# A change to a kernel

A Trainium2 kernel in raw Bass. Each change is traced through the code before it is run; then its result is given, and at the end why.

## The inputs

From the reference program:

~~~python
kernel_name = 'mk_gnn_resnorm_d2_gnn_r8_b2e21c'
~~~

The reference program's inputs, by name, type and shape:

~~~text
x: float32 [12500, 128]
src: int32 [212500]
dst: int32 [212500]
edge_type_8: int32 [212500]
edge_weight: float32 [212500]
L0_gnn_W_msg: float32 [128, 128]
L0_gnn_b_msg: float32 [128]
L0_gnn_W_out: float32 [128, 128]
L0_gnn_b_out: float32 [128]
L1_gnn_w1: float32 [8, 128, 128]
L1_gnn_sl1: float32 [128, 128]
L1_gnn_b1: float32 [128]
L1_gnn_w2: float32 [8, 128, 128]
L1_gnn_sl2: float32 [128, 128]
L1_gnn_b2: float32 [128]
~~~

## The kernel

This version passes the check below. Parts that the changes do not touch are left out, as marked.

~~~python
from contextlib import ExitStack
import concourse.bass as bass
from concourse import mybir
P = 128
F32 = mybir.dt.float32
I32 = mybir.dt.int32
ALU = mybir.AluOpType
ACT = mybir.ActivationFunctionType
AX = mybir.AxisListType.X
UNROLL = 4
RING = 2 * UNROLL
TPG = 8
HALF = TPG // 2
GROUP = TPG * P
ROWS = 104
NO_NODE = float(1 << 20)
LN_EPS = 1e-5
class Block:
    def __init__(self, b, first, u, ring=UNROLL, early=0):
        self.b = b
        self.n = b + first
        self.u = u % ring
        self.early = early
class At:
    def __init__(self, s, u):
        self.s = s
        self.u = u
        self.static = isinstance(s, int)
    def block(self, behind, count, first=0):
        if self.static and not 0 <= self.s + self.u - behind < count:
            return None
        return Block(self.s + (self.u - behind), first, self.u - behind)
    def group(self, q, per_step, count, first=0):
        g = self.s * per_step + (self.u * per_step + q)
        if self.static and not 0 <= g < count:
            return None
        return Block(g, first, self.u * per_step + q, RING)
def pipeline(eng, emit, steps, full):
    lo = -(-(full[0] + UNROLL) // UNROLL)
    hi = max(full[1] // UNROLL, lo)
    for s in range(lo * UNROLL):
        emit(At(s - s % UNROLL, s % UNROLL))
    if hi > lo:
        with eng.Fori(lo, hi) as i:
            for u in range(UNROLL):
                emit(At(i * UNROLL, u))
    for s in range(hi * UNROLL, steps):
        emit(At(s - s % UNROLL, s % UNROLL))
def need(eng, sem, value):
    if isinstance(value, int) and value <= 0:
        return
    eng.wait_ge(sem, value)
def build(nc, x, src, dst, edge_type, edge_weight, W_msg, b_msg, W_out, b_out,
          w1, sl1, b1, w2, sl2, b2, out):
    N, D = x.shape
    E = src.shape[0]
    R = w1.shape[0]
    assert D == P
    BLOCKS = -(-N // P)
    NP = BLOCKS * P
    TAIL = N - (BLOCKS - 1) * P
    GROUPS = -(-(-(-E // GROUP)) // RING) * RING
    EXTRA = -(-BLOCKS // RING) * RING
    SLOTS = -(-(GROUPS + EXTRA) // ROWS) * ROWS
    CHUNKS = SLOTS // ROWS
    assert GROUPS == 2 * ROWS and UNROLL % 2 == 0
    LAG = -(-(GROUPS // 2 * P - N) // P) + 1
    PAIR = RING // UNROLL
    RD = R * D
    H = RD // 2
    ctx = ExitStack()
    with ctx:
        def sb(name, shape, dt=F32):
            return ctx.enter_context(nc.sbuf_tensor(name, shape, dt))
        def sem(name):
            return ctx.enter_context(nc.semaphore(name))
        def ring_sems(name, n):
            return [sem(f"{name}{i}") for i in range(n)]
        msg_table = nc.dram_tensor("msg_table", (N, D), F32, kind="Internal").ap()
        rel_tables = [nc.dram_tensor(f"rel_table{i}", (NP * R, D), F32, kind="Internal").ap()
                      for i in range(2)]
        x1_dram = nc.dram_tensor("x1_dram", (NP, D), F32, kind="Internal").ap()
        agg = sb("agg", [P, NP + P])
        msg_index = sb("msg_index", [P, SLOTS, TPG], I32)
        rel_index = sb("rel_index", [P, SLOTS, TPG], I32)
# ... lines 86 to 88 left out
        unfit_sb = sb("unfit_sb", [1, 1], I32)
        ident = sb("ident", [P, P])
        columns = sb("columns", [P, P])
        ones = sb("ones", [P, P])
        eps = sb("eps", [P, 1])
        wm = sb("wm", [P, D])
        wo = sb("wo", [P, D])
        bo = sb("bo", [1, D])
        bm = sb("bm", [P, D])
        wr = [sb(f"wr{i}", [P, RD]) for i in range(2)]
        ws = [sb(f"ws{i}", [P, D]) for i in range(2)]
        br = [sb(f"br{i}", [P, 1]) for i in range(2)]
        index = sb("index", [P, UNROLL, PAIR * TPG], I32)
        rows = sb("rows", [P, RING, TPG, D])
        onehot = sb("onehot", [P, 2, TPG, P])
        xin = sb("xin", [P, UNROLL, D])
        sums = sb("sums", [P, 2, P])
        y = sb("y", [P, 2, D])
        stats = sb("stats", [P, 2, 6])
        mv = sb("mv", [P, 2, 2])
        std = sb("std", [P, 2, 1])
        rstd = sb("rstd", [P, 2, 1])
        normed = sb("normed", [P, UNROLL, D])
        feat = sb("feat", [P, 2, P])
        tab = sb("tab", [P, UNROLL, RD])
        spare = rows[:, RING // 2:RING, :, :].rearrange("p u t d -> p u (t d)")
        raws = [[sb(f"raw0_{a}", [P, GROUP], F32 if a == "weight" else I32)
                 for a in ("src", "dst", "type", "weight")],
                [spare[:, k, :].bitcast(I32) for k in range(3)] + [spare[:, 3, :]]]
        raw = raws[0]
# ... lines 119 to 123 left out
        before = sb("before", [P, P])
        quads = rows[0:ROWS, 0:RING // 2, :, :].rearrange("p u t (n f) -> p (u t n) f", f=4)
        sorted_dram = nc.dram_tensor("sorted_edges", (SLOTS * GROUP, 4), F32,
                                     kind="Internal").ap()
        member = sb("member", [P, BLOCKS])
        fill = sb("fill", [P, BLOCKS])
        fill_int = sb("fill_int", [P, BLOCKS], I32)
        rank = sb("rank", [P, BLOCKS])
        slot = sb("slot", [P, 1], I32)
        slot_f = sb("slot_f", [P, 1])
        quad = sb("quad", [P, 4])
        bank = [ctx.enter_context(nc.psum_tensor(f"bank{i}", [P, 512], F32)) for i in range(8)]
        ps_tab = [bank[0], bank[1]]
        ps_edge = [bank[2], bank[3]]
        ps_a = bank[4]
        ps_t = [bank[6], bank[7]]
        ps_sheet = [bank[4], bank[5]]
        ps_columns = bank[5][:, 0:P]
        ps_bm = bank[5][:, P:P + D]
        s_const = sem("s_const")
        s_w = sem("s_w")
        s_raw = [ring_sems(f"s_raw{c}", 4) for c in range(2)]
        class LayoutSems:
            def __init__(self, name):
                self.clear = sem(f"{name}_clear")
                self.dve = sem(f"{name}_dve")
                self.flt = sem(f"{name}_flt")
                self.tr = sem(f"{name}_tr")
                self.te = sem(f"{name}_te")
                self.low = sem(f"{name}_low")
                self.cnt = sem(f"{name}_cnt")
                self.flag = sem(f"{name}_flag")
# ... lines 156 to 167 left out
        class NodeSems:
            def __init__(self, name, ln=False, table=False):
                if ln or not table or name == "msg":
                    self.xin = ring_sems(f"{name}_xin", UNROLL)
                    self.xuse = sem(f"{name}_xuse")
                if ln:
                    self.sums = sem(f"{name}_sums")
                    self.a = sem(f"{name}_a")
                    self.bn = sem(f"{name}_bn")
                    self.mv = sem(f"{name}_mv")
                    self.std = sem(f"{name}_std")
                    self.rstd = sem(f"{name}_rstd")
                    self.norm = sem(f"{name}_norm")
                    self.nst = ring_sems(f"{name}_nst", UNROLL)
                if table:
                    self.t = sem(f"{name}_t")
                    self.feat = sem(f"{name}_feat")
                    self.prod = sem(f"{name}_prod")
                    self.tabd = sem(f"{name}_tabd")
                    self.taba = sem(f"{name}_taba")
                    self.agg = sem(f"{name}_agg")
                    self.tst = ring_sems(f"{name}_tst", UNROLL)
        msg_sems = NodeSems("msg", table=True)
        node_sems = [NodeSems("n0", ln=True, table=True), NodeSems("n1", table=True),
                     NodeSems("n2", ln=True)]
        s_cut = sem("s_cut")
        s_pool_turn = sem("s_pool_turn")
# ... lines 195 to 197 left out
        class EdgeSems:
            def __init__(self, name):
                self.index = sem(f"{name}_index")
                self.rows = [ring_sems(f"{name}_rows{k}", 2) for k in range(RING)]
                self.hot = sem(f"{name}_hot")
                self.scaled = sem(f"{name}_scaled")
                self.relu = sem(f"{name}_relu")
                self.prod = sem(f"{name}_prod")
                self.added = sem(f"{name}_added")
        edge_main = EdgeSems("e")
        s_early = ring_sems("s_early", RING)
        s_turned = sem("s_turned")
        s_feat = sem("s_feat")
# ... lines 211 to 213 left out
        IN_ORDER = 2
        LOADS = [1, 3]
        BATCHES = 8
# ... lines 217 to 232 left out
        def load_sorted(eng):
            for c in range(CHUNKS):
                need(eng, lay2.tr, BATCHES * c)
                eng.dma_start(quads, sorted_dram[c * ROWS * GROUP:(c + 1) * ROWS * GROUP, :]
                              .rearrange("(p n) f -> p n f", p=ROWS)).then_inc(s_quads, 16)
        def dve_layout(sems, chunks, sorted_edges):
            link = [0]
            def linked(ins):
                ins.then_inc(sems.dve, 1)
                link[0] += 1
                nc.vector.wait_ge(sems.dve, link[0])
# ... lines 244 to 248 left out
            for c in range(chunks):
# ... lines 250 to 274 left out
                nc.vector.scalar_tensor_tensor(out=f_rel, in0=e_src, scalar=float(R), in1=e_type,
                                               op0=ALU.mult, op1=ALU.add).then_inc(sems.flt, 1)
            nc.vector.wait_ge(sems.low, 1)
            ins = nc.vector.tensor_copy(base_row[0:1, 0:chunks * ROWS],
# ... lines 279 to 318 left out
        def act_layout(sems, chunks):
            batch = 0
            for c in range(chunks):
                for a in (msg_index, place, rel_index, weight):
                    for h in range(2):
                        nc.scalar.wait_ge(sems.tr, batch + 1)
                        nc.scalar.activation(
                            a[:, c * ROWS:(c + 1) * ROWS, h * HALF:(h + 1) * HALF],
                            bank[batch % 8][:, 0:HALF * ROWS].rearrange("p (j g) -> p g j",
                                                                        j=HALF),
                            ACT.Copy).then_inc(sems.te, 1)
                        batch += 1
            nc.scalar.wait_ge(sems.te, batch)
        EP = max(d for d in range(1, P + 1) if E % d == 0)
        TILES = E // EP
        PARTS = -(-TILES // GROUP)
        while TILES % PARTS:
            PARTS += 1
        PT = TILES // PARTS
# ... lines 338 to 356 left out
            def linked(ins):
                ins.then_inc(s_link, 1)
                links[0] += 1
                v.wait_ge(s_link, links[0])
# ... lines 361 to 390 left out
                    def then(ins):
                        ins.then_inc(s_link, 1)
                        step[0] += 1
                        v.wait_ge(s_link, t * each + (first + step[0]))
# ... lines 395 to 418 left out
        def pe_sort():
            p = nc.tensor
            for n in range(2 * PARTS):
# ... lines 422 to 429 left out
                with p.Fori(0, PT) as t:
# ... lines 431 to 433 left out
                    p.matmul(bank[1][:, 0:BLOCKS], ones[0:EP, :], member[0:EP, :],
                             start=True, stop=True).then_inc(s_ranked, 1)
        def pool_sort():
            g = nc.gpsimd
            for u in range(EARLY):
                g.wait_ge(s_early[u], 16 * TPG)
            g.sem_inc(s_drained, 1)
            g.wait_ge(s_blanked, 16 * CHUNKS)
            with g.Fori(0, TILES) as t:
                g.wait_ge(s_quad, t + 1)
                pass_waits(g, s_pool_turn)
                g.indirect_dma_start(sorted_dram,
                                     bass.IndirectOffsetOnAxis(ap=slot[0:EP, :], axis=0),
                                     quad[0:EP, :], None).then_inc(s_dealt, 16)
        def pass_waits(eng, sem):
            eng.sem_inc(sem, 1)
        def rows_in(st):
            return TAIL if isinstance(st.b, int) and st.b == BLOCKS - 1 else P
        def span(st, n=P):
            if isinstance(st.b, int):
                return slice(st.b * P, st.b * P + n)
            return bass.ds(st.b * P, n)
        def loaded(st):
            return (st.n - st.u + UNROLL) * (16 // UNROLL)
        IDX_LEAD = 3
        EARLY = RING
        def group_cols(a, st, lead):
            return a[:, at_index(st.b + lead), :]
        def at_index(b, size=1):
            return slice(b, b + size) if isinstance(b, int) else bass.ds(b, size)
        def gathered(st):
            return (st.n - st.u + RING * (1 - st.early)) * (16 * HALF // RING)
        def act_index(layer, sems, step, lead, first):
            table_index = msg_index if layer == 0 else rel_index
            for q in range(PAIR):
                k = step.u * PAIR + q
                last = Block(step.b * PAIR + (q - RING), first, k, RING)
                if isinstance(last.n, int) and last.n < 0:
                    continue
                for h in range(2):
                    nc.scalar.wait_ge(sems.rows[k][h], gathered(last))
            nc.scalar.activation(
                index[:, step.u, :],
                table_index[:, at_index(step.b * PAIR + lead, PAIR), :].rearrange(
                    "p g t -> p (g t)"), ACT.Copy).then_inc(sems.index, 1)
        def act_relu(layer, sems, st):
            if layer:
                return
            for h in range(2):
                nc.scalar.wait_ge(sems.scaled, st.n * 2 + (h + 1))
                v = rows[:, st.u, h * HALF:(h + 1) * HALF, :]
                nc.scalar.activation(v, v, ACT.Relu).then_inc(sems.relu, 1)
        def pool_gather(layer, sems, st, step):
            table = msg_table if layer == 0 else rel_tables[layer - 1]
            q = st.u % PAIR
            if q == 0:
                nc.gpsimd.wait_ge(sems.index, step.n + 1)
            need(nc.gpsimd, sems.prod, st.n - RING + 1)
            pass_waits(nc.gpsimd, s_pool_turn)
            for t in range(TPG):
                nc.gpsimd.indirect_dma_start(
                    rows[:, st.u, t, :], None, table,
                    bass.IndirectOffsetOnAxis(
                        ap=index[:, step.u, q * TPG + t:q * TPG + t + 1], axis=0)
                ).then_inc(sems.rows[st.u][t // HALF], 16)
        def static_gather(layer, g):
            u = g % RING
            table, table_index = ((rel_tables[layer - 1], rel_index) if layer else
                                  (x if g < EARLY else msg_table, msg_index))
            n = layer * GROUPS + g
            need(nc.gpsimd, edge_main.prod, n - RING + 1)
            pass_waits(nc.gpsimd, s_pool_turn)
            for t in range(TPG):
                nc.gpsimd.indirect_dma_start(
                    rows[:, u, t, :], None, table,
                    bass.IndirectOffsetOnAxis(ap=table_index[:, g, t:t + 1], axis=0)
                ).then_inc(s_early[u] if n < EARLY else edge_main.rows[u][t // HALF], 16)
        def early_gathers():
            nc.gpsimd.wait_ge(lay.te, 2)
            for g in range(EARLY):
                if g == RING // 2:
                    nc.gpsimd.wait_ge(lay.te, BATCHES * IN_ORDER)
                    nc.gpsimd.wait_ge(lay.flag, 1)
                static_gather(0, g)
        def pe_convert(g):
# ... lines 519 to 527 left out
            for h in range(2):
# ... lines 529 to 531 left out
                for j in range(HALF):
                    ins = nc.tensor.matmul(ps_tab[h][:, j * D:(j + 1) * D],
                                           sheet_feat[:, h, j * P:(j + 1) * P], wm[:, :],
                                           start=True, stop=True)
                ins.then_inc(s_product, 1)
        def act_convert(g):
            for h in range(2):
                i = 2 * g + h
                nc.scalar.wait_ge(s_turned, i + 1)
                need(nc.scalar, s_product, i - 1)
                nc.scalar.activation(sheet_feat[:, h, :], ps_t[h][:, :], ACT.Copy
                                     ).then_inc(s_feat, 1)
        def dve_group(layer, sems, st, lead):
            k = st.u % 2
            need(nc.vector, sems.prod, st.n - 1)
            nc.vector.tensor_tensor(
                out=onehot[:, k, :, :],
                in0=ps_columns.unsqueeze(1).to_broadcast([P, TPG, P]),
                in1=group_cols(place, st, lead).rearrange("p o t -> p (o t)").unsqueeze(2)
                .to_broadcast([P, TPG, P]),
                op=ALU.is_equal).then_inc(sems.hot, 1)
            if layer == 0:
                w = group_cols(weight, st, lead)
                convert = st.early and st.b < EARLY
                for h in range(2):
                    if convert:
                        nc.vector.wait_ge(s_product, st.b * 2 + (h + 1))
                    else:
                        nc.vector.wait_ge(sems.rows[st.u][h], gathered(st))
                    for j in range(HALF):
                        t = h * HALF + j
                        product = ps_tab[h][:, j * D:(j + 1) * D]
                        ins = nc.vector.scalar_tensor_tensor(
                            out=rows[:, st.u, t, :],
                            in0=product if convert else rows[:, st.u, t, :],
                            scalar=w[:, 0, t:t + 1],
                            in1=bm[:, :] if convert else ps_bm, op0=ALU.mult, op1=ALU.add)
                    ins.then_inc(sems.scaled, 1)
        def dve_add(sems, st, lead):
            k = st.u % 2
            base = nc.vector.value_load(base_row[0:1, at_index(st.b + lead)], min_val=0,
                                        max_val=N)
            nc.vector.wait_ge(sems.prod, st.n + 1)
            need(nc.vector, sems.added, st.n)
            window = agg[:, bass.ds(base, P)]
            nc.vector.tensor_tensor(out=window, in0=window, in1=ps_edge[k][:, 0:P],
                                    op=ALU.add).then_inc(sems.added, 1)
        def pe_group(layer, sems, st):
            k = st.u % 2
            nc.tensor.wait_ge(sems.hot, st.n + 1)
            need(nc.tensor, sems.added, st.n - 1)
            for h in range(2):
                if layer == 0:
                    nc.tensor.wait_ge(sems.relu, st.n * 2 + (h + 1))
                else:
                    nc.tensor.wait_ge(sems.rows[st.u][h], gathered(st))
                for j in range(HALF):
                    t = h * HALF + j
                    ins = nc.tensor.matmul(ps_edge[k][:, 0:P], rows[:, st.u, t, :],
                                           onehot[:, k, t, :], start=t == 0, stop=t == TPG - 1)
            ins.then_inc(sems.prod, 1)
        def edge_step(eng, layer, sems, at, groups, lead, first):
            steps = groups // PAIR
            if eng is nc.scalar:
                if at.static and at.s + at.u == 0:
                    for s in range(IDX_LEAD):
                        act_index(layer, sems, Block(s, first // PAIR, s), lead, first)
# ... lines 599 to 601 left out
            for q in range(PAIR):
# ... lines 603 to 605 left out
                        dve_group(layer, sems, st, lead)
                    last = at.group(q - 1, PAIR, groups, first)
                    if last is not None:
                        dve_add(sems, last, lead)
                elif st is not None:
                    if eng is nc.scalar:
                        act_relu(layer, sems, st)
                    elif eng is nc.gpsimd:
                        pool_gather(layer, sems, st, at.block(0, steps, first // PAIR))
                    elif eng is nc.tensor:
                        pe_group(layer, sems, st)
        def edge_loop(eng, layer, sems, groups, lead, first):
            steps = groups // PAIR
            pipeline(eng, lambda at: edge_step(eng, layer, sems, at, groups, lead, first),
                     steps + (eng is nc.vector), (1, steps - IDX_LEAD))
        QUAD = 4
        SHEET = QUAD * P
        SHEETS = -(-N // SHEET)
        CUT = (N - (SHEETS - 1) * SHEET) // QUAD
# ... lines 625 to 628 left out
        ZERO = -(-(NP + P) // SHEETS)
        def parts(st):
            return CUT if isinstance(st.b, int) and st.b == SHEETS - 1 else P
        def move_sheet(eng, st, slot, dram, load, semaphores):
            r = parts(st)
            runs = [(0, r)] if r % 16 == 0 else [(0, r // 16 * 16), (r // 16 * 16, r)]
            for n, (p0, p1) in enumerate(runs):
                if p0 == p1:
                    continue
                far = dram[at_index(st.b * SHEET + p0 * QUAD, (p1 - p0) * QUAD), :].rearrange(
                    "(p u) d -> p (u d)", u=QUAD)
                side = slot[p0:p1, st.u, :]
                to, of = (side, far) if load else (far, side)
                eng.dma_start(to, of).then_inc(semaphores[st.u] if n == 0 else s_cut, 16)
        def load_sheet(eng, st):
            need(eng, msg_sems.xuse, st.n - UNROLL + 1)
            move_sheet(eng, st, sheet_in, x, True, msg_sems.xin)
        def message_table(eng):
            s = msg_sems
            def emit(at):
                st = at.block(0, SHEETS)
                if eng is nc.sync and st is not None:
                    eng.wait_ge(s.tabd, st.n + 1)
                    move_sheet(eng, st, sheet_out, msg_table, False, s.tst)
                    ahead = at.block(-UNROLL, SHEETS)
                    if ahead is not None:
                        load_sheet(eng, ahead)
                if eng is nc.tensor and st is not None:
                    r = parts(st)
                    eng.wait_ge(s.xin[st.u], loaded(st))
                    if r % 16:
                        eng.wait_ge(s_cut, 16)
                    need(eng, s.feat, st.n - 1)
                    for u in range(QUAD):
                        ins = eng.transpose(ps_t[st.u % 2][:, u * P:u * P + r],
                                            sheet_in[0:r, st.u, u * D:(u + 1) * D],
                                            ident[0:r, 0:r])
                    ins.then_inc(s.xuse, 1)
                if eng is nc.scalar and st is not None:
                    eng.wait_ge(s.xuse, st.n + 1)
                    need(eng, s.prod, st.n - 1)
                    w = slice(0, parts(st))
                    to, of = (a.rearrange("p (u n) -> p u n", u=QUAD)[:, :, w]
                              for a in (sheet_feat[:, st.u % 2, :], ps_t[st.u % 2][:, :]))
                    eng.activation(to, of, ACT.Copy).then_inc(s.feat, 1)
                    piece = agg[:, st.b * ZERO:min((st.b + 1) * ZERO, NP + P)]
                    eng.activation(piece, ones[:, 0:1].to_broadcast([P, piece.shape[1]]), ACT.Copy,
                                   scale=0.0).then_inc(s_zero, 1)
                if eng is nc.vector and st is not None:
                    r = parts(st)
                    eng.wait_ge(s.prod, st.n + 1)
                    need(eng, s.tst[st.u], loaded(st) - 16)
                    eng.tensor_copy(sheet_out[0:r, st.u, :], ps_sheet[st.u % 2][0:r, :]
                                    ).then_inc(s.tabd, 1)
                st = at.block(1, SHEETS)
                if eng is nc.tensor and st is not None:
                    r = parts(st)
                    eng.wait_ge(s.feat, st.n + 1)
                    need(eng, s.tabd, st.n - 1)
                    for u in range(QUAD):
                        ins = eng.matmul(ps_sheet[st.u % 2][0:r, u * D:(u + 1) * D],
                                         sheet_feat[:, st.u % 2, u * P:u * P + r], wm[:, :],
                                         start=True, stop=True)
                    ins.then_inc(s.prod, 1)
            for n in range(SHEETS + (eng is nc.tensor)):
                emit(At(n - n % UNROLL, n % UNROLL))
        PRODUCTS = (3, 0)
        LAST_STAGE = (4, 1, 2)
        LOAD_AHEAD = 2
        def act_nodes(layer, stage):
            sems = node_sems[layer]
            st = stage(PRODUCTS[layer] + 1) if layer < 2 else None
            if st is not None:
                k = st.u % 2
                nc.scalar.wait_ge(sems.prod, st.n + 1)
                need(nc.scalar, sems.tst[st.u], loaded(st) - 16)
                nc.scalar.activation(tab[:, st.u, H:RD], ps_tab[1][:, :], ACT.Copy
                                     ).then_inc(sems.taba, 1)
                nc.scalar.activation(agg[:, span(st)], ps_t[k][:, P:2 * P], ACT.Identity,
                                     bias=br[layer][:, :]).then_inc(sems.agg, 1)
            st = stage(0)
            if st is not None:
                k = st.u % 2
                if layer == 1:
                    need(nc.scalar, sems.prod, st.n - 1)
                    nc.scalar.activation(feat[:, k, :], agg[:, span(st)], ACT.Relu
                                         ).then_inc(sems.feat, 1)
                else:
                    need(nc.scalar, sems.a, st.n - 1)
                    nc.scalar.activation(sums[:, k, :], agg[:, span(st)],
                                         ACT.Copy if layer == 0 else ACT.Relu
                                         ).then_inc(sems.sums, 1)
            st = stage(3) if layer == 0 else None
            if st is not None:
                k = st.u % 2
                nc.scalar.wait_ge(sems.t, st.n + 1)
                need(nc.scalar, sems.prod, st.n - 1)
                nc.scalar.activation(feat[:, k, :], ps_t[k][:, 0:P], ACT.Copy
                                     ).then_inc(sems.feat, 1)
            st = stage(1)
            if st is not None and layer != 1:
                k = st.u % 2
                nc.scalar.wait_ge(sems.mv, st.n + 1)
                need(nc.scalar, sems.rstd, st.n - 1)
                nc.scalar.activation(std[:, k, :], mv[:, k, 1:2], ACT.Sqrt, bias=eps[:, :]
                                     ).then_inc(sems.std, 1)
        def pe_nodes(layer, stage):
            sems = node_sems[layer]
            st = stage(0) if layer != 1 else None
            if st is not None:
                k = st.u % 2
                nc.tensor.wait_ge(sems.sums, st.n + 1)
                need(nc.tensor, sems.xuse, st.n)
                if layer == 0:
                    nc.tensor.matmul(ps_a[:, 0:D], sums[:, k, :], wo[:, :], start=True,
                                     stop=False)
                    ins = nc.tensor.matmul(ps_a[:, 0:D], ones[0:1, :], bo[0:1, :],
                                           start=False, stop=True)
                else:
                    ins = nc.tensor.transpose(ps_a[:, 0:D], sums[:, k, :], ident[:, :])
                ins.then_inc(sems.a, 1)
            st = stage(2) if layer == 0 else None
            if st is not None:
                k = st.u % 2
                nc.tensor.wait_ge(sems.norm, st.n + 1)
                need(nc.tensor, sems.feat, st.n - 1)
                need(nc.tensor, sems.agg, st.n - 1)
                nc.tensor.transpose(ps_t[k][:, 0:P], normed[:, st.u, :], ident[:, :]
                                    ).then_inc(sems.t, 1)
            st = stage(PRODUCTS[layer]) if layer < 2 else None
            if st is not None:
                k = st.u % 2
                nc.tensor.wait_ge(sems.feat, st.n + 1)
                need(nc.tensor, sems.tabd, st.n)
                need(nc.tensor, sems.agg, st.n)
                for h in range(2):
                    nc.tensor.matmul(ps_tab[h][:, :], feat[:, k, :],
                                     wr[layer][:, h * H:(h + 1) * H], start=True, stop=True)
                nc.tensor.matmul(ps_t[k][:, P:2 * P], ws[layer][:, :], feat[:, k, :],
                                 start=True, stop=True).then_inc(sems.prod, 1)
        def dve_nodes(layer, stage):
            sems = node_sems[layer]
            st = stage(PRODUCTS[layer] + 1) if layer < 2 else None
            if st is not None:
                nc.vector.wait_ge(sems.prod, st.n + 1)
                need(nc.vector, sems.tst[st.u], loaded(st) - 16)
                nc.vector.tensor_copy(tab[:, st.u, 0:H], ps_tab[0][:, :]).then_inc(sems.tabd, 1)
            st = stage(2) if layer != 1 else None
            if st is not None:
                k = st.u % 2
                nc.vector.wait_ge(sems.std, st.n + 1)
                nc.vector.reciprocal(rstd[:, k, :], std[:, k, :]).then_inc(sems.rstd, 1)
                nc.vector.wait_ge(sems.rstd, st.n + 1)
                need(nc.vector, sems.nst[st.u], loaded(st) - 16)
                if layer == 0:
                    need(nc.vector, sems.t, st.n - UNROLL + 1)
                nc.vector.tensor_scalar(normed[:, st.u, :], y[:, k, :], mv[:, k, 0:1],
                                        rstd[:, k, :], ALU.subtract, ALU.mult
                                        ).then_inc(sems.norm, 1)
            st = stage(1) if layer != 1 else None
            if st is not None:
                k = st.u % 2
                nc.vector.wait_ge(sems.xin[st.u], loaded(st))
                nc.vector.wait_ge(sems.a, st.n + 1)
                need(nc.vector, sems.norm, st.n - 1)
                nc.vector.scalar_tensor_tensor(
                    out=y[:, k, :], in0=ps_a[:, 0:D], scalar=0.0, in1=xin[:, st.u, :],
                    op0=ALU.max, op1=ALU.add).then_inc(sems.xuse, 1)
                nc.vector.wait_ge(sems.xuse, st.n + 1)
                nc.vector.bn_stats(stats[:, k, :], y[:, k, :]).then_inc(sems.bn, 1)
                nc.vector.wait_ge(sems.bn, st.n + 1)
                pass_waits(nc.vector, s_dve_turn)
                nc.vector.bn_aggr(mv[:, k, :], stats[:, k, :]).then_inc(sems.mv, 1)
        def sync_nodes(layer, stage):
            sems = node_sems[layer]
            st = stage(-LOAD_AHEAD) if layer != 1 else None
            if st is not None:
                r = rows_in(st) if layer == 0 else P
                need(nc.sync, sems.xuse, st.n - UNROLL + 1)
                nc.sync.dma_start(xin[0:r, st.u, :], (x if layer == 0 else x1_dram)[span(st, r), :]
                                  ).then_inc(sems.xin[st.u], 16)
            st = stage(PRODUCTS[layer] + 1) if layer < 2 else None
            if st is not None:
                nc.sync.wait_ge(sems.tabd, st.n + 1)
                nc.sync.wait_ge(sems.taba, st.n + 1)
                table = rel_tables[layer].rearrange("(n r) d -> n (r d)", r=R)
                nc.sync.dma_start(table[span(st), :], tab[:, st.u, :]).then_inc(sems.tst[st.u], 16)
            st = stage(2) if layer != 1 else None
            if st is not None:
# ... lines 818 to 822 left out
        def node_step(eng, layer, at, lag):
            run = {nc.scalar: act_nodes, nc.tensor: pe_nodes, nc.vector: dve_nodes,
                   nc.sync: sync_nodes}.get(eng)
            if run is not None:
                run(layer, lambda j: at.block(lag + j, BLOCKS))
        def node_loop(eng, layer):
            last = LOAD_AHEAD + LAST_STAGE[layer]
            pipeline(eng, lambda at: node_step(eng, layer, at, LOAD_AHEAD), BLOCKS + last,
                     (last, BLOCKS - 1))
        def fused_edges(eng, layer, step):
            first = layer * GROUPS
            for q in range(PAIR):
# ... lines 835 to 846 left out
                elif eng is nc.tensor:
                    if layer == 0 and g == 0:
                        pe_convert(0)
                    if layer == 0 and g + 1 < EARLY:
                        pe_convert(g + 1)
                    pe_group(layer, edge_main, st)
                elif eng is nc.scalar:
                    if layer == 0 and g == 0:
                        act_convert(0)
                    if layer == 0 and g + 1 < EARLY:
                        act_convert(g + 1)
                    act_relu(layer, edge_main, st)
        def fused_loop(eng, layer):
            steps = GROUPS // PAIR if eng is nc.gpsimd else BLOCKS + LAG + LAST_STAGE[layer]
            for s in range(steps):
                at = At(s - s % UNROLL, s % UNROLL)
                fused_edges(eng, layer, s)
                if eng is nc.scalar and at.block(LAG, BLOCKS) is not None:
                    eng.wait_ge(edge_main.added, min(s * PAIR + 1, GROUPS) + layer * GROUPS)
                node_step(eng, layer, at, LAG)
        def all_stored(eng, ring, blocks=BLOCKS):
            for u in range(UNROLL):
                eng.wait_ge(ring[u], 16 * len(range(u, blocks, UNROLL)))
        def tables_ready(eng, layer):
            if layer == 0:
                all_stored(eng, msg_sems.tst, SHEETS)
                need(eng, s_cut, 32 if CUT % 16 else 0)
            else:
                all_stored(eng, node_sems[layer - 1].tst)
        def layers(eng, unfit):
            def before_edges(layer):
                if eng is nc.gpsimd:
                    tables_ready(eng, layer)
                if eng is nc.vector and layer:
                    eng.wait_ge(node_sems[layer - 1].agg, BLOCKS)
            def before_nodes(layer):
                if eng is nc.sync and layer == 2:
                    all_stored(eng, node_sems[0].nst)
# ... lines 885 to 889 left out
            with eng.If(unfit != 0):
                for layer in range(3):
                    before_edges(layer)
                    if eng is not nc.sync:
                        first = layer * (GROUPS + EXTRA)
                        edge_loop(eng, layer, edge_main, GROUPS, 0, first)
                        eng.wait_ge(edge_main.added, first + GROUPS)
                        edge_loop(eng, layer, edge_main, EXTRA, GROUPS, first + GROUPS)
                        eng.wait_ge(edge_main.added, first + GROUPS + EXTRA)
                    before_nodes(layer)
                    if eng is not nc.gpsimd:
                        node_loop(eng, layer)
        def window_check(eng):
            eng.wait_ge(lay.flag, 1)
            return eng.value_load(unfit_sb[0:1, 0:1], min_val=0, max_val=GROUPS * GROUP)
        weights = (
            (wm[:, :], W_msg), (wo[:, :], W_out), (bo[:, :], b_out.unsqueeze(0)),
            (bm[:, :], b_msg.partition_broadcast(P)),
            (ws[0][:, :], sl1), (ws[1][:, :], sl2),
            (br[0][:, :], b1.unsqueeze(1)), (br[1][:, :], b2.unsqueeze(1)),
            (wr[0][:, :].rearrange("p (r e) -> p r e", r=R), w1.rearrange("r d e -> d r e")),
            (wr[1][:, :].rearrange("p (r e) -> p r e", r=R), w2.rearrange("r d e -> d r e")))
        WEIGHTS = 16 * len(weights)
        @block.sync
        def _(eng):
            load_edges(eng, 0)
            load_edges(eng, 1)
            for b in range(UNROLL):
                load_sheet(eng, Block(b, 0, b))
            message_table(eng)
            unfit = window_check(eng)
            with eng.If(unfit != 0):
                sync_sort(eng)
            layers(eng, unfit)
            for ring in (node_sems[0].tst, node_sems[0].nst, node_sems[1].tst, node_sems[2].nst):
                all_stored(eng, ring)
        @block.gpsimd
        def _(eng):
# ... lines 928 to 932 left out
            eng.memset(eps[:, :], LN_EPS)
            eng.memset(ident[:, :], 0.0).then_inc(s_const, 1)
            eng.wait_ge(s_const, 1)
            eng.affine_select(out=ident[:, :], in_=ident[:, :], compare_op=ALU.not_equal,
# ... lines 937 to 946 left out
        def _(eng):
# ... lines 948 to 958 left out
            eng.wait_ge(s_w, WEIGHTS)
            eng.wait_ge(msg_sems.tabd, SHEETS)
            eng.tensor_copy(ps_columns, columns[:, :])
            eng.tensor_copy(ps_bm, bm[:, :]).then_inc(s_spread, 1)
# ... lines 963 to 965 left out
        def _(eng):
            eng.wait_ge(s_const, 2)
            pe_layout(lay, IN_ORDER, False)
            eng.wait_ge(s_w, WEIGHTS)
            message_table(eng)
            unfit = window_check(eng)
            with eng.If(unfit != 0):
                pe_sort()
                pe_layout(lay2, CHUNKS, True)
            layers(eng, unfit)
        @block.scalar
        def _(eng):
            for to, a in weights:
                eng.dma_start(to, a).then_inc(s_w, 16)
            act_layout(lay, IN_ORDER)
            message_table(eng)
            unfit = window_check(eng)
            with eng.If(unfit != 0):
                act_layout(lay2, CHUNKS)
            eng.wait_ge(s_w, WEIGHTS)
            layers(eng, unfit)
_INS = ['x', 'src', 'dst', 'edge_type_8', 'edge_weight', 'L0_gnn_W_msg', 'L0_gnn_b_msg',
        'L0_gnn_W_out', 'L0_gnn_b_out', 'L1_gnn_w1', 'L1_gnn_sl1', 'L1_gnn_b1', 'L1_gnn_w2',
        'L1_gnn_sl2', 'L1_gnn_b2']
def kernel(**inputs):
# ... lines 991 to 996 left out
    for name in _INS:
        a = _np.ascontiguousarray(inputs[name])
        arrays[f"in_{name}_dram"] = a
        args.append(nc.dram_tensor(f"in_{name}_dram", a.shape, _mybir.dt.from_np(a.dtype),
                                   kind="ExternalInput").ap())
    args.append(nc.dram_tensor("out_0_dram", inputs["x"].shape, _mybir.dt.float32,
# ... lines 1003 to 1007 left out
~~~

## The check

Each version is built for the chip and then run in the instruction-level simulator with its race detector on. The run must end, and the outputs must be finite and agree with the reference within bounds. A version can fail by a data race, a semaphore race, a deadlock, NaN or inf, wrong values, a read of memory that it has not written, or a refusal by the build. The simulator fills memory that was never written with NaN and refuses most reads of bytes that still belong to an earlier tile.

## Change 1, to the kernel above

~~~diff
--- before.py
+++ after.py
@@ -93,7 +93,7 @@
         eps = sb("eps", [P, 1])
         wm = sb("wm", [P, D])
         wo = sb("wo", [P, D])
-        bo = sb("bo", [1, D])
+        bo = sb("bo", [P, D])
         bm = sb("bm", [P, D])
         wr = [sb(f"wr{i}", [P, RD]) for i in range(2)]
         ws = [sb(f"ws{i}", [P, D]) for i in range(2)]
@@ -109,7 +109,7 @@
         std = sb("std", [P, 2, 1])
         rstd = sb("rstd", [P, 2, 1])
         normed = sb("normed", [P, UNROLL, D])
-        feat = sb("feat", [P, 2, P])
+        feat = sb("feat", [P, UNROLL, P])
         tab = sb("tab", [P, UNROLL, RD])
         spare = rows[:, RING // 2:RING, :, :].rearrange("p u t d -> p u (t d)")
         raws = [[sb(f"raw0_{a}", [P, GROUP], F32 if a == "weight" else I32)
@@ -137,6 +137,8 @@
         ps_edge = [bank[2], bank[3]]
         ps_a = bank[4]
         ps_t = [bank[6], bank[7]]
+        ps_turn = bank[6]
+        ps_self = bank[7]
         ps_sheet = [bank[4], bank[5]]
         ps_columns = bank[5][:, 0:P]
         ps_bm = bank[5][:, P:P + D]
@@ -173,6 +175,7 @@
                 if ln:
                     self.sums = sem(f"{name}_sums")
                     self.a = sem(f"{name}_a")
+                    self.z = sem(f"{name}_z")
                     self.bn = sem(f"{name}_bn")
                     self.mv = sem(f"{name}_mv")
                     self.std = sem(f"{name}_std")
@@ -183,6 +186,7 @@
                     self.t = sem(f"{name}_t")
                     self.feat = sem(f"{name}_feat")
                     self.prod = sem(f"{name}_prod")
+                    self.own = sem(f"{name}_own")
                     self.tabd = sem(f"{name}_tabd")
                     self.taba = sem(f"{name}_taba")
                     self.agg = sem(f"{name}_agg")
@@ -201,7 +205,7 @@
                 self.rows = [ring_sems(f"{name}_rows{k}", 2) for k in range(RING)]
                 self.hot = sem(f"{name}_hot")
                 self.scaled = sem(f"{name}_scaled")
-                self.relu = sem(f"{name}_relu")
+                self.ready = sem(f"{name}_ready")
                 self.prod = sem(f"{name}_prod")
                 self.added = sem(f"{name}_added")
         edge_main = EdgeSems("e")
@@ -476,13 +480,16 @@
                 index[:, step.u, :],
                 table_index[:, at_index(step.b * PAIR + lead, PAIR), :].rearrange(
                     "p g t -> p (g t)"), ACT.Copy).then_inc(sems.index, 1)
-        def act_relu(layer, sems, st):
-            if layer:
-                return
+        def act_ready(layer, sems, st):
+            nc.scalar.wait_ge(sems.hot, st.n + 1)
             for h in range(2):
-                nc.scalar.wait_ge(sems.scaled, st.n * 2 + (h + 1))
-                v = rows[:, st.u, h * HALF:(h + 1) * HALF, :]
-                nc.scalar.activation(v, v, ACT.Relu).then_inc(sems.relu, 1)
+                if layer == 0:
+                    nc.scalar.wait_ge(sems.scaled, st.n * 2 + (h + 1))
+                    v = rows[:, st.u, h * HALF:(h + 1) * HALF, :]
+                    nc.scalar.activation(v, v, ACT.Relu).then_inc(sems.ready, 1)
+                else:
+                    nc.scalar.wait_ge(sems.rows[st.u][h], gathered(st))
+                    nc.scalar.sem_inc(sems.ready, 1)
         def pool_gather(layer, sems, st, step):
             table = msg_table if layer == 0 else rel_tables[layer - 1]
             q = st.u % PAIR
@@ -543,7 +550,7 @@
                                      ).then_inc(s_feat, 1)
         def dve_group(layer, sems, st, lead):
             k = st.u % 2
-            need(nc.vector, sems.prod, st.n - 1)
+            need(nc.vector, sems.added, st.n - 1)
             nc.vector.tensor_tensor(
                 out=onehot[:, k, :, :],
                 in0=ps_columns.unsqueeze(1).to_broadcast([P, TPG, P]),
@@ -578,13 +585,8 @@
                                     op=ALU.add).then_inc(sems.added, 1)
         def pe_group(layer, sems, st):
             k = st.u % 2
-            nc.tensor.wait_ge(sems.hot, st.n + 1)
-            need(nc.tensor, sems.added, st.n - 1)
             for h in range(2):
-                if layer == 0:
-                    nc.tensor.wait_ge(sems.relu, st.n * 2 + (h + 1))
-                else:
-                    nc.tensor.wait_ge(sems.rows[st.u][h], gathered(st))
+                nc.tensor.wait_ge(sems.ready, st.n * 2 + (h + 1))
                 for j in range(HALF):
                     t = h * HALF + j
                     ins = nc.tensor.matmul(ps_edge[k][:, 0:P], rows[:, st.u, t, :],
@@ -609,7 +611,7 @@
                         dve_add(sems, last, lead)
                 elif st is not None:
                     if eng is nc.scalar:
-                        act_relu(layer, sems, st)
+                        act_ready(layer, sems, st)
                     elif eng is nc.gpsimd:
                         pool_gather(layer, sems, st, at.block(0, steps, first // PAIR))
                     elif eng is nc.tensor:
@@ -695,36 +697,51 @@
         PRODUCTS = (3, 0)
         LAST_STAGE = (4, 1, 2)
         LOAD_AHEAD = 2
+        def batch_end(st):
+            return st.u == UNROLL - 1 or (isinstance(st.b, int) and st.b == BLOCKS - 1)
+        def batch(st):
+            size = (st.u + 1) * P
+            if isinstance(st.b, int):
+                return slice((st.b - st.u) * P, (st.b - st.u) * P + size)
+            return bass.ds((st.b - st.u) * P, size)
+        def table_free(eng, sems, st):
+            need(eng, sems.taba, st.n)
+            need(eng, sems.tabd, st.n)
+            if st.u == 0:
+                need(eng, sems.own, st.n)
+            if batch_end(st):
+                need(eng, sems.agg, st.n - st.u)
         def act_nodes(layer, stage):
             sems = node_sems[layer]
             st = stage(PRODUCTS[layer] + 1) if layer < 2 else None
             if st is not None:
-                k = st.u % 2
                 nc.scalar.wait_ge(sems.prod, st.n + 1)
                 need(nc.scalar, sems.tst[st.u], loaded(st) - 16)
                 nc.scalar.activation(tab[:, st.u, H:RD], ps_tab[1][:, :], ACT.Copy
                                      ).then_inc(sems.taba, 1)
-                nc.scalar.activation(agg[:, span(st)], ps_t[k][:, P:2 * P], ACT.Identity,
-                                     bias=br[layer][:, :]).then_inc(sems.agg, 1)
+                if batch_end(st):
+                    nc.scalar.wait_ge(sems.own, st.n + 1)
+                    nc.scalar.activation(agg[:, batch(st)], ps_self[:, 0:(st.u + 1) * P],
+                                         ACT.Identity, bias=br[layer][:, :]
+                                         ).then_inc(sems.agg, st.u + 1)
+            st = stage(3) if layer == 0 else None
+            if st is not None:
+                nc.scalar.wait_ge(sems.t, st.n + 1)
+                table_free(nc.scalar, sems, st)
+                nc.scalar.activation(feat[:, st.u, :], ps_turn[:, 0:P], ACT.Copy
+                                     ).then_inc(sems.feat, 1)
             st = stage(0)
             if st is not None:
                 k = st.u % 2
                 if layer == 1:
-                    need(nc.scalar, sems.prod, st.n - 1)
-                    nc.scalar.activation(feat[:, k, :], agg[:, span(st)], ACT.Relu
+                    table_free(nc.scalar, sems, st)
+                    nc.scalar.activation(feat[:, st.u, :], agg[:, span(st)], ACT.Relu
                                          ).then_inc(sems.feat, 1)
                 else:
-                    need(nc.scalar, sems.a, st.n - 1)
+                    need(nc.scalar, sems.xuse, st.n)
                     nc.scalar.activation(sums[:, k, :], agg[:, span(st)],
                                          ACT.Copy if layer == 0 else ACT.Relu
                                          ).then_inc(sems.sums, 1)
-            st = stage(3) if layer == 0 else None
-            if st is not None:
-                k = st.u % 2
-                nc.scalar.wait_ge(sems.t, st.n + 1)
-                need(nc.scalar, sems.prod, st.n - 1)
-                nc.scalar.activation(feat[:, k, :], ps_t[k][:, 0:P], ACT.Copy
-                                     ).then_inc(sems.feat, 1)
             st = stage(1)
             if st is not None and layer != 1:
                 k = st.u % 2
@@ -738,34 +755,29 @@
             if st is not None:
                 k = st.u % 2
                 nc.tensor.wait_ge(sems.sums, st.n + 1)
-                need(nc.tensor, sems.xuse, st.n)
                 if layer == 0:
-                    nc.tensor.matmul(ps_a[:, 0:D], sums[:, k, :], wo[:, :], start=True,
-                                     stop=False)
-                    ins = nc.tensor.matmul(ps_a[:, 0:D], ones[0:1, :], bo[0:1, :],
-                                           start=False, stop=True)
+                    ins = nc.tensor.matmul(ps_a[:, 0:D], sums[:, k, :], wo[:, :], start=True,
+                                           stop=True)
                 else:
                     ins = nc.tensor.transpose(ps_a[:, 0:D], sums[:, k, :], ident[:, :])
                 ins.then_inc(sems.a, 1)
             st = stage(2) if layer == 0 else None
             if st is not None:
-                k = st.u % 2
                 nc.tensor.wait_ge(sems.norm, st.n + 1)
-                need(nc.tensor, sems.feat, st.n - 1)
-                need(nc.tensor, sems.agg, st.n - 1)
-                nc.tensor.transpose(ps_t[k][:, 0:P], normed[:, st.u, :], ident[:, :]
+                nc.tensor.transpose(ps_turn[:, 0:P], normed[:, st.u, :], ident[:, :]
                                     ).then_inc(sems.t, 1)
             st = stage(PRODUCTS[layer]) if layer < 2 else None
             if st is not None:
-                k = st.u % 2
                 nc.tensor.wait_ge(sems.feat, st.n + 1)
-                need(nc.tensor, sems.tabd, st.n)
-                need(nc.tensor, sems.agg, st.n)
                 for h in range(2):
-                    nc.tensor.matmul(ps_tab[h][:, :], feat[:, k, :],
-                                     wr[layer][:, h * H:(h + 1) * H], start=True, stop=True)
-                nc.tensor.matmul(ps_t[k][:, P:2 * P], ws[layer][:, :], feat[:, k, :],
-                                 start=True, stop=True).then_inc(sems.prod, 1)
+                    ins = nc.tensor.matmul(ps_tab[h][:, :], feat[:, st.u, :],
+                                           wr[layer][:, h * H:(h + 1) * H], start=True, stop=True)
+                ins.then_inc(sems.prod, 1)
+                if batch_end(st):
+                    size = (st.u + 1) * P
+                    own = feat[:, 0:st.u + 1, :].rearrange("p u n -> p (u n)")
+                    nc.tensor.matmul(ps_self[:, 0:size], ws[layer][:, :], own,
+                                     start=True, stop=True).then_inc(sems.own, st.u + 1)
         def dve_nodes(layer, stage):
             sems = node_sems[layer]
             st = stage(PRODUCTS[layer] + 1) if layer < 2 else None
@@ -781,18 +793,24 @@
                 nc.vector.wait_ge(sems.rstd, st.n + 1)
                 need(nc.vector, sems.nst[st.u], loaded(st) - 16)
                 if layer == 0:
-                    need(nc.vector, sems.t, st.n - UNROLL + 1)
+                    need(nc.vector, sems.feat, st.n)
                 nc.vector.tensor_scalar(normed[:, st.u, :], y[:, k, :], mv[:, k, 0:1],
                                         rstd[:, k, :], ALU.subtract, ALU.mult
                                         ).then_inc(sems.norm, 1)
             st = stage(1) if layer != 1 else None
             if st is not None:
                 k = st.u % 2
+                nc.vector.wait_ge(sems.a, st.n + 1)
+                value = ps_a[:, 0:D]
+                if layer == 0:
+                    value = ps_a[:, D:2 * D]
+                    nc.vector.tensor_tensor(out=value, in0=ps_a[:, 0:D], in1=bo[:, :], op=ALU.add
+                                            ).then_inc(sems.z, 1)
+                    nc.vector.wait_ge(sems.z, st.n + 1)
                 nc.vector.wait_ge(sems.xin[st.u], loaded(st))
-                nc.vector.wait_ge(sems.a, st.n + 1)
                 need(nc.vector, sems.norm, st.n - 1)
                 nc.vector.scalar_tensor_tensor(
-                    out=y[:, k, :], in0=ps_a[:, 0:D], scalar=0.0, in1=xin[:, st.u, :],
+                    out=y[:, k, :], in0=value, scalar=0.0, in1=xin[:, st.u, :],
                     op0=ALU.max, op1=ALU.add).then_inc(sems.xuse, 1)
                 nc.vector.wait_ge(sems.xuse, st.n + 1)
                 nc.vector.bn_stats(stats[:, k, :], y[:, k, :]).then_inc(sems.bn, 1)
@@ -855,7 +873,7 @@
                         act_convert(0)
                     if layer == 0 and g + 1 < EARLY:
                         act_convert(g + 1)
-                    act_relu(layer, edge_main, st)
+                    act_ready(layer, edge_main, st)
         def fused_loop(eng, layer):
             steps = GROUPS // PAIR if eng is nc.gpsimd else BLOCKS + LAG + LAST_STAGE[layer]
             for s in range(steps):
@@ -903,7 +921,7 @@
             eng.wait_ge(lay.flag, 1)
             return eng.value_load(unfit_sb[0:1, 0:1], min_val=0, max_val=GROUPS * GROUP)
         weights = (
-            (wm[:, :], W_msg), (wo[:, :], W_out), (bo[:, :], b_out.unsqueeze(0)),
+            (wm[:, :], W_msg), (wo[:, :], W_out), (bo[:, :], b_out.partition_broadcast(P)),
             (bm[:, :], b_msg.partition_broadcast(P)),
             (ws[0][:, :], sl1), (ws[1][:, :], sl2),
             (br[0][:, :], b1.unsqueeze(1)), (br[1][:, :], b2.unsqueeze(1)),
~~~

### Trace

1. Hunks in order:
 - `bo` becomes `[P, D]`; `feat` becomes `[P, UNROLL, P]`.
 - `ps_turn` (bank 6) and `ps_self` (bank 7) alias `ps_t`.
 - Semaphores: `z` (two node sets) and `own` (three) are new; `relu` becomes `ready`.
 - `act_relu` becomes `act_ready`: it waits `hot`, and in layers 1 and 2 waits `rows` and issues `sem_inc`.
 - `dve_group` waits `added` instead of `prod`; `pe_group` waits only `ready`.
 - New helpers `batch_end`, `batch`, `table_free`; `act_nodes` is reordered and writes `agg` per batch.
 - `pe_nodes` loses waits and the bias matmul, and gains a batched self matmul.
 - `dve_nodes` adds `bo` into `ps_a[:, D:2D]` and waits `feat` before `normed`.
 - The edge callers are renamed; `b_out` is loaded with `partition_broadcast(P)`.

2. Space and counts. The Bass allocator reserves a one-partition tensor's bytes on all partitions, so `bo` costs nothing more. `feat` grows by 2*128*4 = 1024 bytes. The SBUF total depends on N and on omitted allocations, so it cannot be formed. Five semaphores are added. The printed node sets hold 16+28+11+17 = 72, the edge set 22, `s_early` 8, `s_raw` 8 and two layout sets at least 16. Even with the omitted singles, the count looks below the 256 on the core, of which some are reserved.

3. Edge operands. PE lost `wait_ge(sems.hot, st.n + 1)`. Can it read `onehot` early? ACT waits the same value and then either runs Relu with `then_inc(sems.ready, 1)` or issues `sem_inc`. PE waits `ready >= 2n+1`, then `2n+2`. For n=0 these are 1 and 2; for n=5, 11 and 12. In layer 1 the gather's completion goes to ACT's `rows` wait, then `sem_inc`, then PE. No ACT datapath work produces the layer-1 data, so the sequencer-issued increment announces only what ACT has already waited for.

4. Could a layer-1 `sem_inc` overtake layer 0's last Relu increment? The Trainium skill's PSUM page warns that a sequencer instruction does not prove that earlier engine work has completed. The first layer-1 increment waits `hot >= GROUPS+1`. DVE reaches that only after `eng.wait_ge(node_sems[layer - 1].agg, BLOCKS)`. Those node blocks follow the layer-0 adds, hence `prod`, hence all `ready` values. The two kinds of increment are separated.

5. `ps_edge` and `onehot` reuse. Group n now needs `added >= n-1` on DVE, so groups 0..n-2 have been read out of `ps_edge`. `dve_add` itself waits `prod >= n+1`, so `added >= n-1` also covers the old `prod >= n-1`. Does DVE wait on itself for ever? In `edge_step` the order is group n, add n-1; at n=2 add 0 is already issued. The DVE lines of `fused_edges` are left out, but ACT's `min(s * PAIR + 1, GROUPS)` wait agrees with adds through 2s by step s, a lag of one. A longer lag cannot be asserted from the printed code.

6. ACT now blocks on rows in layers 1 and 2. In the unfit path `act_index` runs `IDX_LEAD` = 3 steps ahead, so the gather for group 2s has its index before ACT waits for those rows. The pool's `prod >= n-7` comes from earlier PE groups. This loop closes.

7. Layer-0 node steps, with relative step s. ACT does product(s-4), feat(s-3), sums(s), std(s-1).
 - Product(s-4) waits `prod` from PE at step s-1.
 - Feat(s-3) waits `t` from PE at s-1, `taba` from ACT's preceding line, and `tabd` from the first part of DVE's step s.
 - Sums(s) waits `xuse >= s`, from DVE handling s-1, whose `a` came at step s-1.
 - DVE's norm(s-2) waits feat of s-3, which ACT issues before sums; its std came at s-1.
 - PE then takes sums(s), norm(s-2), feat(s-3). No cycle appears; had feat stayed after std, norm(s-2) and mv(s-1) would have formed one.

8. `ps_turn` is single-buffered. Before block b's transpose, DVE has waited `feat >= b`, so ACT has finished reading block b-1 from bank 6; PE waits `norm >= b+1`. For b=0 nothing earlier in the node pass exists; for b=5 `feat` is at least 5. The same wait protects `normed` because feat follows `t`, and the `nst` wait remains.

9. `feat` slots and `ps_tab`. At b=4, slot 0 is overwritten only after `own >= 4`, so PE's batch matmul over slots 0..3 is complete; slots 1..3 follow that wait on ACT. `taba >= n` and `tabd >= n` precede feat n, so PE's lost `tabd` and `agg` waits are carried through `feat >= n+1`.

10. `ps_self`. At u=3, PE multiplies a 512-column `own` into bank 7: 512 fp32 is exactly one 2 KiB bank. It increments by 4, and ACT waits `own >= n+1`. For b=7, `table_free` demands `agg >= 4` before feat 7, so the previous bank contents have been read. A final partial batch with u=0 needs the preceding `agg` on ACT in the same step: the product section is printed first. Increments sum to BLOCKS. The skill says compute semaphores increment by 1, which leaves some doubt over `then_inc(..., st.u + 1)`; no printed line forbids a larger count.

11. The batched `agg` write. For b=7 it covers blocks 4..7; their sums or feat reads came earlier and reach this write through PE's `own`. Edge windows still pending lie beyond blocks already consumed, and the write is of older blocks. The next layer's DVE waits `agg >= BLOCKS`. In `pipeline`, dynamic steps end before BLOCKS-1, so `batch_end` need not detect the last block there.

12. Layer 1. At step b, ACT handles product(b-1), then feat(b). `prod >= b` came from PE at b-1, and `tabd >= b` from DVE's step b. The `own` for a batch end comes from PE one step earlier. Layer 2 uses only the sums/xuse chain: `xuse >= n` implies `a >= n`, covering both `sums[k]` and `ps_a`.

13. The new DVE addition reads `ps_a[:, 0:D]` and SBUF `bo`: one PSUM tensor input and a 4-byte PSUM output. It waits `a`, and the following instruction waits `z >= n+1`. PE's next write to bank 4 comes after `sums`, which ACT gates with `xuse >= n`; the consumer of `value` raises `xuse`, so no same-bank collision remains. `bo` is loaded under `s_w`, awaited by vector before filling `ps_bm`. Bias addition stays before the max, so values agree.

14. No certain fault emerges. The riskiest new access is the batch write into bank 7, closed by `need(eng, sems.agg, st.n - st.u)` before the batch-end feat. Remaining doubt lies in the multi-count increment and the omitted fused lines. The forecast is that the version should pass.

Verdict before the run: it passes the check (chance of passing: 83 in 100).

### Result

The version passed the check. It also gave the right result on a Trainium2 chip.

## Why change 1 passed

A near version deadlocked:

~~~text
DeadlockException: Deadlock detected!
simulate(): machine quiescent with 46 timeline(s) still parked — deadlock:
  core 0 I-225: parked on SemWait { wait: SyncWait { sync_type: semaphore, id: 165, ant_name: Some("n0_norm"), wait_mode: sem_ge_imm, wait_value: Some(2), wait_reg: None }, receive_overhead_ns: 0 }
  core 0 I-24716: parked on SemWait { wait: SyncWait { sync_type: semaphore, id: 171, ant_name: Some("n0_feat"), wait_mode: sem_ge_imm, wait_value: Some(1), wait_reg: None }, receive_overhead_ns: 7 }
[cut]
~~~

From that version to this one:

~~~diff
--- before.py
+++ after.py
@@ -725,4 +725,10 @@
                                          ACT.Identity, bias=br[layer][:, :]
                                          ).then_inc(sems.agg, st.u + 1)
+            st = stage(3) if layer == 0 else None
+            if st is not None:
+                nc.scalar.wait_ge(sems.t, st.n + 1)
+                table_free(nc.scalar, sems, st)
+                nc.scalar.activation(feat[:, st.u, :], ps_turn[:, 0:P], ACT.Copy
+                                     ).then_inc(sems.feat, 1)
             st = stage(0)
             if st is not None:
@@ -737,10 +743,4 @@
                                          ACT.Copy if layer == 0 else ACT.Relu
                                          ).then_inc(sems.sums, 1)
-            st = stage(3) if layer == 0 else None
-            if st is not None:
-                nc.scalar.wait_ge(sems.t, st.n + 1)
-                table_free(nc.scalar, sems, st)
-                nc.scalar.activation(feat[:, st.u, :], ps_turn[:, 0:P], ACT.Copy
-                                     ).then_inc(sems.feat, 1)
             st = stage(1)
             if st is not None and layer != 1:
~~~

The easiest place to break is ACT's order inside one layer-0 node step. Take relative step 3. `sums` for block 3 now waits `need(nc.scalar, sems.xuse, st.n)`, so `xuse` >= 3. DVE raises that count for block 2 only after its earlier section has normalised block 1, behind `need(nc.vector, sems.feat, st.n)`, so `feat` >= 1. Block 0's `feat` copy must therefore precede `sums` on ACT's in-order queue. The kernel places `st = stage(3) if layer == 0 else None` before `st = stage(0)`.

The near version had the copy after `sums`. ACT then waits for `xuse`, DVE for `feat`, and the copy sits behind ACT's wait. The message shows `n0_feat` >= 1, which is DVE before block 1's `normed`: the only other such wait, PE's product of block 0, stands behind `wait_ge(sems.sums, st.n + 1)` for block 3, where PE is held. For the same reason `n0_norm` >= 2 is not PE's transpose of block 1; it is likely the sync engine's store of block 1, in the lines left out. ACT's `n0_xuse` >= 3 is likely among the cut lines. The only difference is the position of that copy.

The starting kernel survived the old order because `sums` waited only `sems.a` >= n-1 and `normed` only `sems.t` >= n-3. The rule, in-order issue with blocking waits, is in the skill page (ScalarE and VectorE are strict FIFO); the cycle is in the code.

The trace in hindsight. The forecast was right. Step 7 decided it: "norm(s-2) waits feat of s-3, which ACT issues before sums" is the closing order, and the near version's message confirms it.

Step 7 is false in "had feat stayed after std": before the change the copy stood after `sums` and before `std`. In the near version the cycle closes through `sums` and `xuse` >= 3, not through `std` and `mv`.

The pass settles step 10's doubt: `then_inc(sems.own, st.u + 1)`, up to 4, is accepted and worked on the chip. Step 5's add lag rested partly on `fused_edges` lines left out. The semaphore counts in step 2, the `feat` slots in step 9 and the `agg` count of 4 for block 7 in step 10 recount correctly.

To carry over. When a wait is tightened or moved to another engine in a software-pipelined step, list each engine's waits and increments in issue order for one concrete step, and check that no increment sits behind a wait that needs it through another engine's queue.
